# A change to a kernel

A Trainium2 kernel in raw Bass. Each change is traced through the code before it is run; then its result is given, and at the end why.

## The inputs

From the reference program:

~~~python
kernel_name = 'mk_macaron_d1_jaxref_r8_d6e7a3'
_drawn_inputs = setup_inputs
def setup_inputs(seed: int=0):
    np.random.seed(seed)
    _w = jnp.asarray
    def _L0_attn_setup():
        import jax, jax.numpy as jnp
        import numpy as np
        C = 128
        H = 16
        K = 2
        B, N = (4, 512)
        def _heads(t):
            shp = t.shape
            d = shp[-1] // H
            t = t.reshape(shp[:-1] + (H, d))
            return jnp.swapaxes(t, -2, -3)
        key = jax.random.key(seed)
        ks_ = jax.random.split(key, 12)
        s = 1.0 / np.sqrt(C)
        inp = {'x': jax.random.normal(ks_[0], (B, N, C), dtype=jnp.float32), 'Wq': jax.random.normal(ks_[1], (C, C), dtype=jnp.float32) * s, 'bq': jnp.zeros((C,), dtype=jnp.float32), 'Wk': jax.random.normal(ks_[2], (K, C, C), dtype=jnp.float32) * s, 'bk': jnp.zeros((K, C), dtype=jnp.float32), 'Wv': jax.random.normal(ks_[3], (K, C, C), dtype=jnp.float32) * s, 'bv': jnp.zeros((K, C), dtype=jnp.float32), 'Wo': jax.random.normal(ks_[4], (C, C), dtype=jnp.float32) * s, 'bo': jnp.zeros((C,), dtype=jnp.float32), 'ln_g': jnp.ones((C,), dtype=jnp.float32), 'ln_b': jnp.zeros((C,), dtype=jnp.float32)}
        return inp
    _L0_attn_in = _L0_attn_setup()
    def _L0_ffn_setup():
        import jax, jax.numpy as jnp
        import numpy as np
        B, T, DIM = (2, 256, 128)
        H, DH, E, K = (16, 64, 8, 2)
        key = jax.random.key(seed)
        ks = jax.random.split(key, 7)
        s = 0.02
        return {'x': jax.random.normal(ks[0], (B, T, DIM), jnp.float32), 'Wq': jax.random.normal(ks[1], (H, DH, DIM), jnp.float32) * s, 'Wk': jax.random.normal(ks[2], (H, DH, DIM), jnp.float32) * s, 'Wv': jax.random.normal(ks[3], (E, DH, DIM), jnp.float32) * s, 'Ws': jax.random.normal(ks[4], (H, E, DIM), jnp.float32) * s, 'Wd': jax.random.normal(ks[5], (H, E, DIM), jnp.float32) * s, 'Wo': jax.random.normal(ks[6], (E, DIM, DH), jnp.float32) * s}
    _L0_ffn_in = _L0_ffn_setup()
    _d = {'L0_attn_x': _L0_attn_in['x'], 'L0_attn_Wq': _L0_attn_in['Wq'], 'L0_attn_bq': _L0_attn_in['bq'], 'L0_attn_Wk': _L0_attn_in['Wk'], 'L0_attn_bk': _L0_attn_in['bk'], 'L0_attn_Wv': _L0_attn_in['Wv'], 'L0_attn_bv': _L0_attn_in['bv'], 'L0_attn_Wo': _L0_attn_in['Wo'], 'L0_attn_bo': _L0_attn_in['bo'], 'L0_attn_ln_g': _L0_attn_in['ln_g'], 'L0_attn_ln_b': _L0_attn_in['ln_b'], 'L0_ffn_Wq': _L0_ffn_in['Wq'], 'L0_ffn_Wk': _L0_ffn_in['Wk'], 'L0_ffn_Wv': _L0_ffn_in['Wv'], 'L0_ffn_Ws': _L0_ffn_in['Ws'], 'L0_ffn_Wd': _L0_ffn_in['Wd'], 'L0_ffn_Wo': _L0_ffn_in['Wo']}
    _x0 = _d['L0_attn_x']
    _d['L0_attn_x'] = jax.random.normal(jax.random.fold_in(jax.random.key(seed), 1), (32, 256, 128), dtype=_x0.dtype)
    del _x0
    return _d
def setup_inputs(seed=0):
    import zlib
    import numpy as np
    out = dict(_drawn_inputs(seed))
    spreads = {'L0_attn_bq': (0.0, 0.1),
     'L0_attn_bk': (0.0, 0.614),
     'L0_attn_bv': (0.0, 0.597),
     'L0_attn_bo': (0.0, 0.1),
     'L0_attn_ln_g': (1.0, 0.2),
     'L0_attn_ln_b': (0.0, 0.1)}
    factors = {'L0_ffn_Wq': 8.0,
     'L0_ffn_Wk': 8.0,
     'L0_ffn_Wv': 4.11,
     'L0_ffn_Ws': 5.856,
     'L0_ffn_Wd': 6.32,
     'L0_ffn_Wo': 4.148}
    for name, (base, spread) in spreads.items():
        noise = np.random.default_rng([zlib.crc32(name.encode()), seed]).standard_normal(out[name].shape)
        drawn = base * np.exp(spread * noise) if base else spread * noise
        out[name] = jnp.asarray(drawn.astype(out[name].dtype))
    for name, factor in factors.items():
        out[name] = (out[name] * factor).astype(out[name].dtype)
    return out
~~~

## The kernel

This version passes the check below. Parts that the changes do not touch are left out, as marked.

~~~python
from contextlib import ExitStack
import concourse.bass as bass
from concourse import mybir
F32 = mybir.dt.float32
F32R = mybir.dt.float32r
ALU = mybir.AluOpType
ACT = mybir.ActivationFunctionType
AX_X = mybir.AxisListType.X
P = 128
TK = 16
EPS = 1e-5
MISC = 3
XRING = 8
LOWEST = -3.0e38
WINDOWS = (4, 6, 1, 5)
def macaron_kernel(nc, x, WqT, WkT, WvT, WgT, WoT, aWq, aWkv, aWo, b_q, b_kv, b_o, ln_g, ln_b,
                   ident_d, order_d, delta_d, ramp_d, heads_d, out):
    NSEQ, T, C = x.shape
    NT = T // P
    E, DH = WoT.shape[1], WoT.shape[0]
    H = WqT.shape[1] // DH
    HP = H // 2
    NG = T // TK
    NP = 2 * NG
    G2 = 2 * E
    HR = P // G2
    R = H // HR
    QG = 4
    NC = NG // QG
    CH = 2
    NCH = HP // CH
    QRING = 3
    QSCALE = float(DH) ** -0.5
    SSCALE = (1.0 / 512.0) ** 2
    assert C == P and 2 * DH == P and TK * HP == P and TK * E == P and T == 2 * P and H == 16
    ctx = ExitStack()
    with ctx:
        def sb(name, shape, dtype=F32):
            return ctx.enter_context(nc.sbuf_tensor(name, shape, dtype))
        def pb(name, shape):
            return ctx.enter_context(nc.psum_tensor(name, shape, F32))
# ... lines 42 to 50 left out
        wo = sb("wo", [P, E, C])
# ... lines 52 to 59 left out
        X = sb("X", [P, XRING, NT, C])
        XN = sb("XN", [P, 2, NT, C])
        XNT = sb("XNT", [P, 3, T])
        XKT = sb("XKT", [P, 2, T])
        STAT = sb("STAT", [P, 3, NT, 6])
        MV = sb("MV", [P, 3, NT, 2])
        RSTD = sb("RSTD", [P, 3, NT])
        power = sb("power", [P, NT])
        LO = sb("LO", [P, 2, CH, T], F32R)
        QS = sb("QS", [P, QRING, CH, 2, T], F32R)
        KS = sb("KS", [P, QRING, CH, 2, T], F32R)
        KL = sb("KL", [P, QRING, CH, T], F32R)
        GE = sb("GE", [2 * G2, T, HP])
        GS = sb("GS", [P, NP, 2, E])
        F1 = sb("F1", [P, NP, 2, E])
        FW = sb("FW", [P, NP, 2, E])
        GM = sb("GM", [P, NP, 2, E])
        MAXV = sb("MAXV", [P, NP * 2])
        MAXR = sb("MAXR", [P, NP * 2])
        SG = sb("SG", [P, NP, E])
        MIX = sb("MIX", [P, 2, NG, E])
        MASK = sb("MASK", [P, 3, NP, E])
        PJ = sb("PJ", [DH, T, E])
        PR = sb("PR", [P, NG, DH])
        BLK = sb("BLK", [P, 2, QG * 2, TK * E])
        MT = sb("MT", [P, 2, NC, QG * HP])
        BT = sb("BT", [P, 2, 2, QG, P])
        VT = sb("VT", [P, T, HP])
        V = sb("V", [P, 2, NT, HP, P])
        PB = sb("PB", [P, 4, NT, T])
        PT = sb("PT", [P, 4, NT, T])
        NMAX = sb("NMAX", [P, 4, NT])
        SUM = sb("SUM", [P, 4, NT])
        RSUM = sb("RSUM", [P, 4, NT])
        AT = sb("AT", [P, 2, T, HP])
        AN = sb("AN", [P, 2, QG, P])
        OT = sb("OT", [P, E, T])
        KV = sb("KV", [P, NT, 4 * C])
        S0 = sb("S0", [P, C])
        ST = sb("ST", [P, C])
        AQ = sb("AQ", [P, T])
        AO = sb("AO", [P, NT, C])
        AON = sb("AON", [P, NT, C])
        AOT = sb("AOT", [P, T])
        psS = [pb(f"psS{i}", [P, NT, T]) for i in range(2)]
        psT = [pb(f"psT{i}", [P, NT, T]) for i in range(2)]
        psO = pb("psO", [P, T])
        psM = [pb(f"psM{i}", [P, 512]) for i in range(MISC)]
        count, handle = {}, {}
        def sem(name):
            handle[name] = ctx.enter_context(nc.semaphore(name))
            count[name] = 0
            return name
# ... lines 113 to 127 left out
        s_ptc = sem("s_ptc")
        s_pv = sem("s_pv")
        s_oc = sem("s_oc")
        s_fill = [sem(f"s_fill{i}") for i in range(MISC)]
        s_free = [sem(f"s_free{i}") for i in range(MISC)]
        queue = {"pe": [], "dve": [], "act": [], "pool": [], "sp": []}
        waited = {}
        def put(engine, step, waits=(), signal=None, by=1):
            for name, value in waits:
                if value > waited.get((engine, name), 0):
                    waited[engine, name] = value
                    queue[engine].append(("wait", name, value))
            queue[engine].append(("do", step, signal, by))
            if signal is not None:
                count[signal] += by
                return signal, count[signal]
        def play(engine, eng):
            for what in queue[engine]:
                if what[0] == "wait":
                    eng.wait_ge(handle[what[1]], what[2])
                else:
                    ins = what[1](eng)
                    if what[2] is not None:
                        ins.then_inc(handle[what[2]], what[3])
        def copy(engine, dst, src, waits, signal, scale=None):
            if engine == "act":
                return put("act", lambda e: e.activation(dst, src, ACT.Copy, scale=scale or 1.0),
                           waits, signal)
            if scale is None:
                return put("dve", lambda e: e.tensor_copy(dst, src), waits, signal)
            return put("dve", lambda e: e.tensor_scalar(dst, src, scale, None, ALU.mult), waits, signal)
        bank_at = [0]
        bank_free = [[] for _ in range(MISC)]
        def fill(steps, waits):
            b = bank_at[0] % MISC
            bank_at[0] += 1
            todo = steps(psM[b])
            for n, step in enumerate(todo):
                last = n == len(todo) - 1
                full = put("pe", step, list(waits) + bank_free[b] if n == 0 else (),
                           s_fill[b] if last else None)
            return b, full
        def drain(b, full, engine, dst, src, waits=(), scale=None):
            m = copy(engine, dst, src, [full, *waits], s_free[b], scale)
            bank_free[b] = [m]
            return m
        load = [0.0]
        def mm(dst, lhsT, rhs, start=True, stop=True):
            columns = max(64, rhs.free_size()) * (1 if lhsT.free_size() > DH else 0.5)
            load[0] += 4 * columns / 2400
            return lambda e: e.matmul(dst, lhsT, rhs, start=start, stop=stop)
        def tr(dst, src):
            k = src.shape[0]
            load[0] += 2 * P / 2400
            return lambda e: e.transpose(dst, src, ident[0:k, 0:k])
# ... lines 183 to 186 left out
        def load_x(s):
            waits = [stored[s - XRING]] if s >= XRING else []
            loaded_x[s] = put("sp", lambda e: e.dma_start(X[:, s % XRING], x[s].rearrange("(n p) c -> p n c", p=P)),
                              waits, s_x[s % XRING], 16)
        load_x(0)
        for dst, src in consts:
            put("sp", lambda e, d=dst, s=src: e.dma_start(d[:], s), (), s_const, 16)
        for half in range(2):
            put("sp", lambda e, h=half: e.dma_start(wo[h * DH:(h + 1) * DH], WoT), (), s_const, 16)
        for dst, src in ((bq, b_q), (lng, ln_g), (lnb, ln_b)):
            put("sp", lambda e, d=dst, s=src: e.dma_start(d[:, :], s.rearrange("(p a) -> p a", a=1)), (), s_const, 16)
        for dst, src in ((bkv, b_kv), (bo, b_o)):
# ... lines 199 to 204 left out
        powers = put("pool", lambda e: e.memset(power[:, :], -0.5), (), s_pool)
        def layernorm(k, src, dst, ready, dst_free):
            for n in range(NT):
                m = put("dve", lambda e, n=n: e.bn_stats(STAT[:, k, n, :], src(n)), ready, s_dve)
            for n in range(NT):
                m = put("dve", lambda e, n=n: e.bn_aggr(MV[:, k, n, :], STAT[:, k, n, :]), [m], s_dve)
            yield
            m = put("pool", lambda e: e.tensor_scalar(RSTD[:, k, :], MV[:, k, :, 1], EPS, None, ALU.add), [m], s_pool)
            m = put("pool", lambda e: e.tensor_tensor(RSTD[:, k, :], RSTD[:, k, :], power[:, :], ALU.pow), [m, powers], s_pool)
            yield
            for n in range(NT):
                m2 = put("dve", lambda e, n=n: e.tensor_scalar(dst(n), src(n), MV[:, k, n, 0:1], RSTD[:, k, n:n + 1],
                                                               ALU.subtract, ALU.mult), [m, *dst_free], s_dve)
            normed[k] = m2
        normed = {}
        x_ready = {}
        free = {}
        made = {}
        def transpose_tokens(k, src, dst):
            b, full = fill(lambda M: [tr(M[:, n * P:(n + 1) * P], src(n)) for n in range(NT)], [normed[k], const])
            return b, full
        stages = []
        clock = [0.0]
        sizes = {}
        class Background:
            LIGHT = 0.1
            def __init__(self, steps, kind, start, end):
                self.steps, self.kind, self.start, self.end = steps, kind, start, end
                self.size, self.at, self.done = sizes.get(kind, 20.0), 0.0, False
            def step(self):
                before = load[0]
                if next(self.steps, "end") == "end":
                    self.done = True
                    sizes[self.kind] = self.at
                self.at += load[0] - before + self.LIGHT
            def due(self, now):
                goal = self.size * (now - self.start) / (self.end - self.start)
                return not self.done and self.at < goal
            def finish(self):
                while not self.done:
                    self.step()
        def choose(p):
            m = made["GS", p]
            gall, f1, fw, gm = ([t[:, :, :, :].rearrange("p a b e -> p (a b) e") for t in (GS, F1, FW, GM)])
            shape = [P, 2 * NP, E]
            def over_e(t):
                return t[:, :].unsqueeze(2).to_broadcast(shape)
            ramps = ramp[:, :].unsqueeze(1).to_broadcast(shape)
            sig = put("act", lambda e: e.activation(SG[:, :, :], GS[:, :, 0, :], ACT.Exp, scale=-1.0),
                      [m, *free.get("SG", [])], s_act)
            yield
            def pick(values, m, chosen):
                m = put("dve", lambda e: e.tensor_reduce(MAXV[:, :], values, AX_X, ALU.max), [m], s_dve)
                yield
                m = put("dve", lambda e: e.tensor_tensor(fw, values, over_e(MAXV), ALU.is_equal), [m], s_dve)
                yield
                m = put("dve", lambda e: e.tensor_tensor(fw, fw, ramps, ALU.mult), [m], s_dve)
                yield
                m = put("dve", lambda e: e.tensor_reduce(MAXR[:, :], fw, AX_X, ALU.max), [m], s_dve)
                yield
                m = put("dve", lambda e: e.tensor_tensor(chosen, fw, over_e(MAXR), ALU.is_equal), [m], s_dve)
                made["pick"] = m
                yield
            yield from pick(gall, m, f1)
            m = put("dve", lambda e: e.scalar_tensor_tensor(gm, f1, LOWEST, gall, ALU.mult, ALU.add),
                    [made["pick"]], s_dve)
            yield from pick(gm, m, gm)
            m = made["pick"]
            put("dve", lambda e: e.tensor_tensor(MASK[:, p % 3, :, :], F1[:, :, 1, :], GM[:, :, 1, :], ALU.add),
                [m, *free.get(("MASK", p % 3), [])], s_dve)
            made["MASK", p] = (s_dve, count[s_dve])
            m = put("dve", lambda e: e.tensor_tensor(F1[:, :, 0, :], F1[:, :, 0, :], GM[:, :, 0, :], ALU.add), [m], s_dve)
            yield
            m2 = put("dve", lambda e: e.tensor_scalar(SG[:, :, :], SG[:, :, :], 1.0, None, ALU.add), [sig], s_dve)
            m2 = put("dve", lambda e: e.reciprocal(SG[:, :, :], SG[:, :, :]), [m2, m], s_dve)
            yield
            m = put("dve", lambda e: e.tensor_tensor(MIX[:, :, :, :].rearrange("p a g e -> p g a e"),
                                                     F1[:, :, 0, :].rearrange("p (g a) e -> p g a e", a=2),
                                                     SG[:, :, :].rearrange("p (g a) e -> p g a e", a=2), ALU.mult),
                    [m2], s_dve)
            free["SG"] = [m]
            free["GS"] = [m]
            yield
            mt = put("dve", lambda e: e.transpose(MT[:, :, :, :].rearrange("p a b c -> p (a b c)"),
                                                  MIX[:, :, :, :].rearrange("p a g e -> p (a g e)")),
                     [m, *free.get("MT", [])], s_dve)
            made["MT", p] = mt
            yield
            made["BT", p] = [value_blocks(c, mt) for c in range(2)]
        def norm(p, s):
            if s not in loaded_x:
                load_x(s)
            ready = x_ready.get(s, [loaded_x[s]])
            yield from layernorm(0, lambda n: X[:, s % XRING, n, :], lambda n: XN[:, 0, n, :], ready, free.get("XN0", []))
        def project(c, k):
            p, i = divmod(c, NCH)
            o, ring = p % 2, c % QRING
            w, xt, stack = ((wq, XNT, QS), (wk, XKT, KS))[k]
            both, lo = stack[:, ring, :, :, :], (LO[:, c % 2, :, :], KL[:, ring, :, :])[k]
            scale = (QSCALE, 1.0)[k]
            stack_free = free.get(("QK", ring), [])
            b, full = fill(lambda M: [mm(M[:, j * T:(j + 1) * T], w[:, (CH * i + j) * P:(CH * i + j + 1) * P], xt[:, o, :])
                                      for j in range(CH)], made["XT", p])
            free["XNT" if k == 0 else "XKT", o] = [full]
            src = psM[b][:, :].rearrange("p (j t) -> p j t", j=CH)
            m = put("act", lambda e: e.activation(both, src.unsqueeze(2).to_broadcast([P, CH, 2, T]), ACT.Copy, scale=scale),
                    [full, *stack_free], s_hi)
            low = put("dve", lambda e: e.scalar_tensor_tensor(lo, src, scale, both[:, :, 0, :].bitcast(F32), ALU.mult, ALU.subtract),
                      [m, *(stack_free if k else free.get(("LO", c % 2), []))], s_free[b])
            bank_free[b] = [low]
            for par in range(2):
                own, other = slice(par * DH, par * DH + DH), slice(DH - par * DH, 2 * DH - par * DH)
                moved = (LO[own, c % 2, :, :], both[own, :, par, :])[k]
                dma = put("sp", lambda e, par=par, other=other, moved=moved:
                          e.dma_start(both[other, :, par, :].bitcast(F32), moved.bitcast(F32)),
                          [low], s_move[2 * k + c % 2], 16)
            if k == 0:
                free["LO", c % 2] = [dma]
            made["QK"[k], c] = [low, dma]
        def prologue(p):
            o = p % 2
            b, full = transpose_tokens(0, lambda n: XN[:, 0, n, :], None)
            free["XN0"] = [full]
            xnt = drain(b, full, "act", XNT[:, o, :], psM[b][:, 0:T], free.get(("XNT", o), []))
            b, full = fill(lambda M: [(lambda e, n=n: e.transpose(M[:, n * P:(n + 1) * P], XN[:, 0, n, :], keyorder[:, :]))
                                      for n in range(NT)], [normed[0], const])
            free["XN0"] = [full]
            xkt = drain(b, full, "dve", XKT[:, o, :], psM[b][:, 0:T], free.get(("XKT", o), []))
            made["XT", p] = [xnt, xkt]
            yield
            b, full = fill(lambda M: [mm(M[:, r * T:(r + 1) * T], wg[:, r * P:(r + 1) * P], XNT[:, o, :])
                                      for r in range(R)], [xnt])
            for q in range(HR // 2):
                ge = drain(b, full, "act", GE[:, :, q::HR // 2].rearrange("p t r -> p r t"),
                           psM[b][q * 2 * G2:(q + 1) * 2 * G2, :].rearrange("p (r t) -> p r t", r=R), free.get("GE", []))
            yield
            pj = []
            for i in range(2):
                b, full = fill(lambda M: [mm(M[:, j * T:(j + 1) * T], wv[:, (2 * i + j) * P:(2 * i + j + 1) * P], XKT[:, o, :])
                                          for j in range(2)], [xkt])
                for half in range(2):
                    src = psM[b][half * DH:(half + 1) * DH, :].rearrange("p (j t) -> p j t", j=2)
                    dst = PJ[:, :, 4 * i + half:4 * i + half + 3:2].rearrange("p t j -> p j t")
                    m = drain(b, full, ("act", "dve")[i], dst, src, free.get("PJ", []))
                pj.append(m)
                yield
            for i in range(2):
                half = NG // 2
                b, full = fill(lambda M: [tr(M[:, g * DH:(g + 1) * DH],
                                             PJ[:, (i * half + g) * TK:(i * half + g + 1) * TK, :].rearrange("d t e -> d (t e)"))
                                          for g in range(half)], pj)
                pr = drain(b, full, "act", PR[:, i * half:(i + 1) * half, :],
                           psM[b][:, :].rearrange("p (g d) -> p g d", d=DH), free.get("PR", []))
                yield
            free["PJ"] = [full]
            made["PR", p] = pr
            b, full = fill(lambda M: [tr(M[:, g * 2 * G2:(g + 1) * 2 * G2], GE[:, g * TK:(g + 1) * TK, :].rearrange("p t h -> p (t h)"))
                                      for g in range(NG)], [ge])
            free["GE"] = [full]
            m = drain(b, full, "act", GS[:, :, :, :].rearrange("p a b e -> p (a b e)"), psM[b][:, :], free.get("GS", []))
            made["GS", p] = m
        def values(p):
            o, pr = p % 2, made["PR", p]
            mt = made["MT", p]
            bt = made["BT", p]
            for c in range(NC):
                b, full = fill(lambda M: [mm(M[par * DH:(par + 1) * DH, k * P:(k + 1) * P], PR[:, c * QG + k, :],
                                             BT[:, c % 2, par, k, :]) for k in range(QG) for par in range(2)], [bt[c], pr])
                free["BT", c % 2] = [full]
                free["PR"] = [full]
                if c + 2 < NC:
                    bt.append(value_blocks(c + 2, mt))
                made["VT", c] = drain(b, full, ("act", "dve")[c % 2], VT[:, c * QG * TK:(c + 1) * QG * TK, :],
                                      psM[b][:, :].rearrange("p (t h) -> p t h", h=HP), free.get("VT", []))
                yield
            free["MT"] = [bt[-1]]
            for i in range(4):
                jt, hp0 = i // 2, 4 * (i % 2)
                b, full = fill(lambda M: [tr(M[:, j * P:(j + 1) * P], VT[:, jt * P:(jt + 1) * P, hp0 + j]) for j in range(4)],
                               [made["VT", a] for a in range(NC)])
                made["V", p, i] = drain(b, full, ("act", "dve")[i % 2], V[:, o, jt, hp0:hp0 + 4, :],
                                        psM[b][:, :].rearrange("p (j t) -> p j t", j=4), free.get(("V", o), []))
                yield
            free["VT"] = [full]
        def value_blocks(b, ready):
            shape = [P, QG, TK, HP]
            d4 = delta[:, :].rearrange("p (t h) -> p t h", h=HP).unsqueeze(1).to_broadcast(shape)
            for par in range(2):
                dst = BT[:, b % 2, par, :, :].rearrange("p k (t h) -> p k t h", h=HP)
                gates = MT[:, par, b, :].rearrange("p (k h) -> p k h", h=HP).unsqueeze(2).to_broadcast(shape)
                m = put("pool", lambda e, dst=dst, gates=gates: e.tensor_tensor(dst, gates, d4, ALU.mult),
                        [ready, const, *free.get(("BT", b % 2), [])], s_blk)
            return m
        def blocks(c, gates, ready):
            shape = [P, QG * 2, TK, E]
            dst = BLK[:, c % 2, :, :].rearrange("p a (t e) -> p a t e", e=E)
            g4 = gates.unsqueeze(2).to_broadcast(shape)
            d4 = delta[:, :].rearrange("p (t e) -> p t e", e=E).unsqueeze(1).to_broadcast(shape)
            return put("pool", lambda e: e.tensor_tensor(dst, g4, d4, ALU.mult),
                       [ready, const, *free.get(("BLK", c % 2), [])], s_blk)
        def epilogue(p, s, attention):
            o = p % 2
            def mask_blocks(c):
                return blocks(c, MASK[:, p % 3, c * QG * 2:(c + 1) * QG * 2, :], made["MASK", p])
            blk = [mask_blocks(c) for c in range(2)]
            yield
            an = [None] * NC
            for c in range(NC + 1):
                if c < NC:
                    b, full = fill(lambda M: [tr(M[:, j * P:(j + 1) * P],
                                                 AT[:, o, (c * QG + j) * TK:(c * QG + j + 1) * TK, :].rearrange("p t h -> p (t h)"))
                                              for j in range(QG)], [made["AT", p]])
                    an[c] = drain(b, full, ("act", "dve")[c % 2], AN[:, c % 2, :, :],
                                  psM[b][:, :].rearrange("p (j t) -> p j t", j=QG), free.get(("AN", c % 2), []))
                    if c == NC - 1:
                        free["AT", o] = [full]
                    yield
                if c > 0:
                    a = c - 1
                    b, full = fill(lambda M: [mm(M[par * DH:(par + 1) * DH, g * P:(g + 1) * P],
                                                 AN[:, a % 2, g, par * DH:(par + 1) * DH], BLK[:, a % 2, 2 * g + par, :])
                                              for g in range(QG) for par in range(2)], [an[a], blk[a]])
                    free["AN", a % 2] = [full]
                    free["BLK", a % 2] = [full]
                    if a + 2 < NC:
                        blk.append(mask_blocks(a + 2))
                    n = QG * TK
                    made["OT", a] = drain(b, full, ("act", "dve")[a % 2],
                                          OT[:, :, a * n:(a + 1) * n].rearrange("p e t -> p t e"),
                                          psM[b][:, :].rearrange("p (t e) -> p t e", e=E), free.get("OT", []))
                    yield
            free["MASK", p % 3] = [blk[-1]]
            b, full = fill(lambda M: [mm(M[:, n * C:(n + 1) * C], OT[:, e, n * P:(n + 1) * P], wo[:, e, :], e == 0, e == E - 1)
                                      for n in range(NT) for e in range(E)], [made["OT", a] for a in range(NC)])
            free["OT"] = [full]
            xs = X[:, s % XRING, :, :].rearrange("p n c -> p (n c)")
            m = put("dve", lambda e, b=b: e.scalar_tensor_tensor(xs, psM[b][:, 0:NT * C], 0.5, xs, ALU.mult, ALU.add),
                    [full], s_free[b])
            bank_free[b] = [m]
            x_ready[s] = [m]
            yield
            if not attention:
                stored[s] = put("sp", lambda e: e.dma_start(out[s].rearrange("(n p) c -> p n c", p=P), X[:, s % XRING]),
                                [m], s_out, 16)
        def attend(s):
            xs = X[:, s % XRING, :, :].rearrange("p n c -> p (n c)")
            m, = x_ready[s]
            yield from layernorm(1, lambda n: X[:, s % XRING, n, :], lambda n: XN[:, 1, n, :], [m], free.get("XN1", []))
            yield
            b, full = transpose_tokens(1, lambda n: XN[:, 1, n, :], None)
            free["XN1"] = [full]
            xnt = drain(b, full, "act", XNT[:, 2, :], psM[b][:, 0:T], free.get("XNT1", []))
            yield
            for n in range(NT):
                b, full = fill(lambda M: [mm(M[:, :], XNT[:, 2, n * P:(n + 1) * P], awkv[:, :])], [xnt, resid])
                kv = put("dve", lambda e, b=b, n=n: e.tensor_tensor(KV[:, n, :], psM[b][:, :], bkv[:, :], ALU.add),
                         [full, *free.get("KV", [])], s_free[b])
                bank_free[b] = [kv]
                yield
            b, full = fill(lambda M: [mm(M[:, 0:T], awq[:, :], XNT[:, 2, :])], [xnt, resid])
            free["XNT1"] = [full]
            aq = put("dve", lambda e, b=b: e.tensor_scalar(AQ[:, :], psM[b][:, 0:T], bq[:, 0:1], None, ALU.add),
                     [full, *free.get("AQ", [])], s_free[b])
            bank_free[b] = [aq]
            yield
            b, full = fill(lambda M: [mm(M[:, k * C:(k + 1) * C], KV[:, n, k * C:(k + 1) * C], KV[:, n, (2 + k) * C:(3 + k) * C],
                                         n == 0, n == NT - 1) for k in range(2) for n in range(NT)], [kv])
            free["KV"] = [full]
            m = put("dve", lambda e, b=b: e.scalar_tensor_tensor(S0[:, :], psM[b][:, 0:C], SSCALE, headmask[:, :],
                                                                 ALU.mult, ALU.mult), [full], s_dve)
            m = put("dve", lambda e, b=b: e.tensor_tensor(ST[:, :], psM[b][:, C:2 * C], S0[:, :], ALU.mult),
                    [m, *free.get("ST", [])], s_free[b])
            bank_free[b] = [m]
            yield
            b, full = fill(lambda M: [mm(M[:, n * C:(n + 1) * C], AQ[:, n * P:(n + 1) * P], ST[:, :]) for n in range(NT)],
                           [aq, m])
            free["ST"] = free["AQ"] = [full]
            m = drain(b, full, "act", AO[:, :, :], psM[b][:, 0:NT * C].rearrange("p (n c) -> p n c", n=NT),
                      free.get("AO", []))
            yield
            yield from layernorm(2, lambda n: AO[:, n, :], lambda n: AON[:, n, :], [m], free.get("AON", []))
            free["AO"] = [normed[2]]
            yield
            b, full = transpose_tokens(2, lambda n: AON[:, n, :], None)
            free["AON"] = [full]
            m = put("dve", lambda e, b=b: e.tensor_scalar(AOT[:, :], psM[b][:, 0:T], lng[:, 0:1], lnb[:, 0:1], ALU.mult, ALU.add),
                    [full, *free.get("AOT", [])], s_free[b])
            bank_free[b] = [m]
            yield
            b, full = fill(lambda M: [mm(M[:, n * C:(n + 1) * C], AOT[:, n * P:(n + 1) * P], awo[:, :]) for n in range(NT)], [m])
            free["AOT"] = [full]
            m = put("dve", lambda e, b=b: e.tensor_tensor(xs, psM[b][:, 0:NT * C], xs, ALU.add), [full], s_free[b])
            bank_free[b] = [m]
            xn = X[:, s % XRING, :, :]
            m = put("pool", lambda e: e.tensor_tensor(xn, xn, bo[:, :].unsqueeze(1).to_broadcast([P, NT, C]), ALU.add),
                    [m], s_pool)
            x_ready[s] = [m]
# ... lines 502 to 505 left out
        ptb_free = [[] for _ in range(4)]
        maxed, normed_head, copied = {}, {}, {}
        exped = {}
        def scores(n):
            p, h = divmod(n, H)
            par, r, c, j = h % 2, n % 4, n // (2 * CH), h // 2 % CH
            ring, own = c % QRING, slice(par * DH, par * DH + DH)
            for it in range(NT):
                q = QS[:, ring, j, par, it * P:(it + 1) * P]
                put("pe", lambda e, it=it, q=q: e.matmul(psS[n % 2][:, it, :], q, KS[:, ring, j, par, :], start=True, stop=False),
                    [*made["Q", c], *made["K", c], *score_free[n % 2]] if it == 0 else ())
                m = put("pe", lambda e, it=it, q=q: e.matmul(psS[n % 2][:, it, :], q[own], KL[own, ring, j, :], start=False, stop=True),
                        (), s_score if it == NT - 1 else None)
            if h % (2 * CH) == 2 * CH - 1:
                free["QK", ring] = [m]
            maxed[n] = put("dve", lambda e: e.tensor_reduce(NMAX[:, r, :], psS[n % 2][:, :, :], AX_X, ALU.max, negate=True),
                           [m], s_max)
        def exponentials(n):
            r = n % 4
            for it in range(NT):
                m = put("act", lambda e, it=it: e.activation(PB[:, r, it, :], psS[n % 2][:, it, :], ACT.Exp,
                                                            bias=NMAX[:, r, it:it + 1], accum_out=SUM[:, r, it:it + 1]),
                        [maxed[n], *pb_free[r]], s_exp)
            score_free[n % 2] = exped[n] = [m]
        def normalise(n):
            r = n % 4
            m = put("dve", lambda e: e.reciprocal(RSUM[:, r, :], SUM[:, r, :]), exped[n], s_rsum)
            for it in range(NT):
                m2 = put("dve", lambda e, it=it: e.tensor_scalar(PB[:, r, it, :], PB[:, r, it, :], RSUM[:, r, it:it + 1],
                                                                 None, ALU.mult), [m], s_norm)
            normed_head[n] = m2
        def turn(n):
            r = n % 4
            steps = [tr(psT[n % 2][:, jt, it * P:(it + 1) * P], PB[:, r, it, jt * P:(jt + 1) * P])
                     for it in range(NT) for jt in range(NT)]
            for k, step in enumerate(steps):
                m = put("pe", step, [normed_head[n], *pt_free[n % 2]] if k == 0 else (), s_pt if k == 3 else None)
            pb_free[r] = [m]
            m = copy("act", PT[:, n % 4, :, :], psT[n % 2][:, :, :], [m, *ptb_free[n % 4]], s_ptc)
            pt_free[n % 2] = [m]
            copied[n] = m
        def product(n):
            p, h = divmod(n, H)
            o, hp = p % 2, h // 2
            vs = [made["V", p, 2 * jt + hp // 4] for jt in range(NT)]
            for jt in range(NT):
                for par in range(2):
                    first = jt == par == 0
                    last = jt == NT - 1 and par == 1
                    m = put("pe", mm(psO[par * DH:(par + 1) * DH, :], V[:, o, jt, hp, par * DH:(par + 1) * DH],
                                     PT[:, (n + par) % 4, jt, :], jt == 0, jt == NT - 1),
                            [copied[n], copied[n + 1], *vs, *o_free] if first else (), s_pv if last else None)
            ptb_free[n % 4] = ptb_free[(n + 1) % 4] = [m]
            if h == H - 2:
                free["V", o] = [m]
            m = put("act", lambda e: e.activation(AT[:, o, :, hp], psO[:, :], ACT.Copy), [m, *free.get(("AT", o), [])], s_oc)
            o_free[:] = [m]
            made["AT", p] = m
        LEAD = 4
        order = [(s, True) for s in range(min(LEAD, NSEQ))]
        for s in range(NSEQ):
            order.append((s, False))
            if s + LEAD < NSEQ:
                order.append((s + LEAD, True))
        if NSEQ < LEAD:
            raise ValueError("too few sequences")
        for first in (norm(0, order[0][0]), prologue(0), choose(0), values(0), norm(1, order[1][0])):
            for _ in first:
                pass
        total = len(order) * H
        for c in range(2):
            for k in range(2):
                project(c, k)
        scores(0)
        exponentials(0)
        W = WINDOWS
        def finish(kind):
            for w in stages:
                if w.kind == kind:
                    w.finish()
        for n in range(total + 5):
            clock[0] = n
            p, h = divmod(n, H)
            if h == 0 and p + 1 < len(order):
                stages.append(Background(prologue(p + 1), "prologue", n, n + W[0]))
            if h == W[0] and p + 1 < len(order):
                finish("prologue")
                stages.append(Background(choose(p + 1), "choose", n, n + W[1]))
            if h == W[0] + W[1] and p + 1 < len(order):
                finish("choose")
                stages.append(Background(values(p + 1), "values", n + W[2], n + W[2] + W[3]))
            if h == H - 4 and p + 2 < len(order):
                finish("attend")
                stages.append(Background(norm(p + 2, order[p + 2][0]), "norm", n, n + 3))
            if h == 0 and 2 <= p and order[p - 2][1]:
                stages.append(Background(attend(order[p - 2][0]), "attend", n, n + H - 5))
            if h == 3 and 0 < p <= len(order):
                stages.append(Background(epilogue(p - 1, *order[p - 1]), order[p - 1][1], n, n + H - 3.75))
            def background(now):
                while any([w.due(now) for w in stages]):
                    for w in list(stages):
                        if w.due(now):
                            w.step()
            if n + 1 < total:
                if (n + 1) % H == 0:
                    for w in stages:
                        w.finish()
                    stages.clear()
                scores(n + 1)
            c = (n + 6) // (2 * CH)
            if 2 <= c < total // (2 * CH) and (n + 6) % (2 * CH) < 2:
                project(c, (n + 6) % 2)
            background(n + 0.25)
            if n < total:
                normalise(n)
            background(n + 0.5)
            if n + 1 < total:
                exponentials(n + 1)
            if 2 <= n <= total + 1:
                turn(n - 2)
            background(n + 0.75)
            if n >= 4 and (n - 4) % 2 == 0 and n - 4 < total:
                product(n - 4)
            background(n + 1)
        for w in stages:
            w.finish()
        queue["sp"].append(("wait", s_out, count[s_out]))
        block = ctx.enter_context(nc.Block())
        @block.sync
        def _(eng):
            play("sp", eng)
        @block.tensor
        def _(eng):
            play("pe", eng)
        @block.vector
        def _(eng):
            play("dve", eng)
        @block.scalar
        def _(eng):
            play("act", eng)
        @block.gpsimd
        def _(eng):
            play("pool", eng)
def kernel(**inputs):
# ... lines 650 to 683 left out
    args = [nc.dram_tensor(f"in_{k}", v.shape, mybir.dt.from_np(v.dtype), kind="ExternalInput").ap()
            for k, v in arrays.items()]
    out = nc.dram_tensor("out", x.shape, F32, kind="ExternalOutput").ap()
# ... lines 687 to 690 left out
~~~

## The check

Each version is built for the chip and then run in the instruction-level simulator with its race detector on. The run must end, and the outputs must be finite and agree with the reference within bounds. A version can fail by a data race, a semaphore race, a deadlock, NaN or inf, wrong values, a read of memory that it has not written, or a refusal by the build. The simulator fills memory that was never written with NaN and refuses most reads of bytes that still belong to an earlier tile.

## Change 1, to the kernel above

~~~diff
--- before.py
+++ after.py
@@ -12,7 +12,12 @@
 MISC = 3
 XRING = 8
 LOWEST = -3.0e38
-WINDOWS = (4, 6, 1, 5)
+SPANS = {"prologue": (0, 4), "choose": (4, 10), "values": (11, 15.9), "attend": (0, 11), "norm": (12, 15), "epilogue": (3, 15.3)}
+TURN = "SCNETP"
+COPIES = {"XNT": "a", "XKT": "v", "GE": "a", "PJ": "av", "PR": "aa", "GS": "a", "VT": "avav", "V": "avav", "AN": "avav",
+          "OT": "avav", "AX": "a", "AO": "a", "PT": "aaaa", "AT": "a"}
+LIGHT = 0.1
+TLAG = 2
 def macaron_kernel(nc, x, WqT, WkT, WvT, WgT, WoT, aWq, aWkv, aWo, b_q, b_kv, b_o, ln_g, ln_b,
                    ident_d, order_d, delta_d, ramp_d, heads_d, out):
     NSEQ, T, C = x.shape
@@ -149,6 +154,8 @@
                     ins = what[1](eng)
                     if what[2] is not None:
                         ins.then_inc(handle[what[2]], what[3])
+        def on(what, k=0):
+            return {"a": "act", "v": "dve"}[COPIES[what][k % len(COPIES[what])]]
         def copy(engine, dst, src, waits, signal, scale=None):
             if engine == "act":
                 return put("act", lambda e: e.activation(dst, src, ACT.Copy, scale=scale or 1.0),
@@ -227,7 +234,6 @@
         clock = [0.0]
         sizes = {}
         class Background:
-            LIGHT = 0.1
             def __init__(self, steps, kind, start, end):
                 self.steps, self.kind, self.start, self.end = steps, kind, start, end
                 self.size, self.at, self.done = sizes.get(kind, 20.0), 0.0, False
@@ -236,7 +242,7 @@
                 if next(self.steps, "end") == "end":
                     self.done = True
                     sizes[self.kind] = self.at
-                self.at += load[0] - before + self.LIGHT
+                self.at += load[0] - before + LIGHT
             def due(self, now):
                 goal = self.size * (now - self.start) / (self.end - self.start)
                 return not self.done and self.at < goal
@@ -325,17 +331,17 @@
             o = p % 2
             b, full = transpose_tokens(0, lambda n: XN[:, 0, n, :], None)
             free["XN0"] = [full]
-            xnt = drain(b, full, "act", XNT[:, o, :], psM[b][:, 0:T], free.get(("XNT", o), []))
+            xnt = drain(b, full, on("XNT"), XNT[:, o, :], psM[b][:, 0:T], free.get(("XNT", o), []))
             b, full = fill(lambda M: [(lambda e, n=n: e.transpose(M[:, n * P:(n + 1) * P], XN[:, 0, n, :], keyorder[:, :]))
                                       for n in range(NT)], [normed[0], const])
             free["XN0"] = [full]
-            xkt = drain(b, full, "dve", XKT[:, o, :], psM[b][:, 0:T], free.get(("XKT", o), []))
+            xkt = drain(b, full, on("XKT"), XKT[:, o, :], psM[b][:, 0:T], free.get(("XKT", o), []))
             made["XT", p] = [xnt, xkt]
             yield
             b, full = fill(lambda M: [mm(M[:, r * T:(r + 1) * T], wg[:, r * P:(r + 1) * P], XNT[:, o, :])
                                       for r in range(R)], [xnt])
             for q in range(HR // 2):
-                ge = drain(b, full, "act", GE[:, :, q::HR // 2].rearrange("p t r -> p r t"),
+                ge = drain(b, full, on("GE"), GE[:, :, q::HR // 2].rearrange("p t r -> p r t"),
                            psM[b][q * 2 * G2:(q + 1) * 2 * G2, :].rearrange("p (r t) -> p r t", r=R), free.get("GE", []))
             yield
             pj = []
@@ -345,7 +351,7 @@
                 for half in range(2):
                     src = psM[b][half * DH:(half + 1) * DH, :].rearrange("p (j t) -> p j t", j=2)
                     dst = PJ[:, :, 4 * i + half:4 * i + half + 3:2].rearrange("p t j -> p j t")
-                    m = drain(b, full, ("act", "dve")[i], dst, src, free.get("PJ", []))
+                    m = drain(b, full, on("PJ", i), dst, src, free.get("PJ", []))
                 pj.append(m)
                 yield
             for i in range(2):
@@ -353,7 +359,7 @@
                 b, full = fill(lambda M: [tr(M[:, g * DH:(g + 1) * DH],
                                              PJ[:, (i * half + g) * TK:(i * half + g + 1) * TK, :].rearrange("d t e -> d (t e)"))
                                           for g in range(half)], pj)
-                pr = drain(b, full, "act", PR[:, i * half:(i + 1) * half, :],
+                pr = drain(b, full, on("PR"), PR[:, i * half:(i + 1) * half, :],
                            psM[b][:, :].rearrange("p (g d) -> p g d", d=DH), free.get("PR", []))
                 yield
             free["PJ"] = [full]
@@ -361,7 +367,7 @@
             b, full = fill(lambda M: [tr(M[:, g * 2 * G2:(g + 1) * 2 * G2], GE[:, g * TK:(g + 1) * TK, :].rearrange("p t h -> p (t h)"))
                                       for g in range(NG)], [ge])
             free["GE"] = [full]
-            m = drain(b, full, "act", GS[:, :, :, :].rearrange("p a b e -> p (a b e)"), psM[b][:, :], free.get("GS", []))
+            m = drain(b, full, on("GS"), GS[:, :, :, :].rearrange("p a b e -> p (a b e)"), psM[b][:, :], free.get("GS", []))
             made["GS", p] = m
         def values(p):
             o, pr = p % 2, made["PR", p]
@@ -374,7 +380,7 @@
                 free["PR"] = [full]
                 if c + 2 < NC:
                     bt.append(value_blocks(c + 2, mt))
-                made["VT", c] = drain(b, full, ("act", "dve")[c % 2], VT[:, c * QG * TK:(c + 1) * QG * TK, :],
+                made["VT", c] = drain(b, full, on("VT", c), VT[:, c * QG * TK:(c + 1) * QG * TK, :],
                                       psM[b][:, :].rearrange("p (t h) -> p t h", h=HP), free.get("VT", []))
                 yield
             free["MT"] = [bt[-1]]
@@ -382,7 +388,7 @@
                 jt, hp0 = i // 2, 4 * (i % 2)
                 b, full = fill(lambda M: [tr(M[:, j * P:(j + 1) * P], VT[:, jt * P:(jt + 1) * P, hp0 + j]) for j in range(4)],
                                [made["VT", a] for a in range(NC)])
-                made["V", p, i] = drain(b, full, ("act", "dve")[i % 2], V[:, o, jt, hp0:hp0 + 4, :],
+                made["V", p, i] = drain(b, full, on("V", i), V[:, o, jt, hp0:hp0 + 4, :],
                                         psM[b][:, :].rearrange("p (j t) -> p j t", j=4), free.get(("V", o), []))
                 yield
             free["VT"] = [full]
@@ -414,7 +420,7 @@
                     b, full = fill(lambda M: [tr(M[:, j * P:(j + 1) * P],
                                                  AT[:, o, (c * QG + j) * TK:(c * QG + j + 1) * TK, :].rearrange("p t h -> p (t h)"))
                                               for j in range(QG)], [made["AT", p]])
-                    an[c] = drain(b, full, ("act", "dve")[c % 2], AN[:, c % 2, :, :],
+                    an[c] = drain(b, full, on("AN", c), AN[:, c % 2, :, :],
                                   psM[b][:, :].rearrange("p (j t) -> p j t", j=QG), free.get(("AN", c % 2), []))
                     if c == NC - 1:
                         free["AT", o] = [full]
@@ -429,20 +435,21 @@
                     if a + 2 < NC:
                         blk.append(mask_blocks(a + 2))
                     n = QG * TK
-                    made["OT", a] = drain(b, full, ("act", "dve")[a % 2],
+                    made["OT", a] = drain(b, full, on("OT", a),
                                           OT[:, :, a * n:(a + 1) * n].rearrange("p e t -> p t e"),
                                           psM[b][:, :].rearrange("p (t e) -> p t e", e=E), free.get("OT", []))
                     yield
             free["MASK", p % 3] = [blk[-1]]
-            b, full = fill(lambda M: [mm(M[:, n * C:(n + 1) * C], OT[:, e, n * P:(n + 1) * P], wo[:, e, :], e == 0, e == E - 1)
-                                      for n in range(NT) for e in range(E)], [made["OT", a] for a in range(NC)])
+            for n in range(NT):
+                b, full = fill(lambda M: [mm(M[:, 0:C], OT[:, e, n * P:(n + 1) * P], wo[:, e, :], e == 0, e == E - 1)
+                                          for e in range(E)], [made["OT", a] for a in range(NC)])
+                xs = X[:, s % XRING, n, :]
+                m = put("dve", lambda e, b=b, xs=xs: e.scalar_tensor_tensor(xs, psM[b][:, 0:C], 0.5, xs, ALU.mult, ALU.add),
+                        [full], s_free[b])
+                bank_free[b] = [m]
+                yield
             free["OT"] = [full]
-            xs = X[:, s % XRING, :, :].rearrange("p n c -> p (n c)")
-            m = put("dve", lambda e, b=b: e.scalar_tensor_tensor(xs, psM[b][:, 0:NT * C], 0.5, xs, ALU.mult, ALU.add),
-                    [full], s_free[b])
-            bank_free[b] = [m]
             x_ready[s] = [m]
-            yield
             if not attention:
                 stored[s] = put("sp", lambda e: e.dma_start(out[s].rearrange("(n p) c -> p n c", p=P), X[:, s % XRING]),
                                 [m], s_out, 16)
@@ -453,7 +460,7 @@
             yield
             b, full = transpose_tokens(1, lambda n: XN[:, 1, n, :], None)
             free["XN1"] = [full]
-            xnt = drain(b, full, "act", XNT[:, 2, :], psM[b][:, 0:T], free.get("XNT1", []))
+            xnt = drain(b, full, on("AX"), XNT[:, 2, :], psM[b][:, 0:T], free.get("XNT1", []))
             yield
             for n in range(NT):
                 b, full = fill(lambda M: [mm(M[:, :], XNT[:, 2, n * P:(n + 1) * P], awkv[:, :])], [xnt, resid])
@@ -479,7 +486,7 @@
             b, full = fill(lambda M: [mm(M[:, n * C:(n + 1) * C], AQ[:, n * P:(n + 1) * P], ST[:, :]) for n in range(NT)],
                            [aq, m])
             free["ST"] = free["AQ"] = [full]
-            m = drain(b, full, "act", AO[:, :, :], psM[b][:, 0:NT * C].rearrange("p (n c) -> p n c", n=NT),
+            m = drain(b, full, on("AO"), AO[:, :, :], psM[b][:, 0:NT * C].rearrange("p (n c) -> p n c", n=NT),
                       free.get("AO", []))
             yield
             yield from layernorm(2, lambda n: AO[:, n, :], lambda n: AON[:, n, :], [m], free.get("AON", []))
@@ -541,7 +548,7 @@
             for k, step in enumerate(steps):
                 m = put("pe", step, [normed_head[n], *pt_free[n % 2]] if k == 0 else (), s_pt if k == 3 else None)
             pb_free[r] = [m]
-            m = copy("act", PT[:, n % 4, :, :], psT[n % 2][:, :, :], [m, *ptb_free[n % 4]], s_ptc)
+            m = copy(on("PT", n), PT[:, n % 4, :, :], psT[n % 2][:, :, :], [m, *ptb_free[n % 4]], s_ptc)
             pt_free[n % 2] = [m]
             copied[n] = m
         def product(n):
@@ -558,7 +565,7 @@
             ptb_free[n % 4] = ptb_free[(n + 1) % 4] = [m]
             if h == H - 2:
                 free["V", o] = [m]
-            m = put("act", lambda e: e.activation(AT[:, o, :, hp], psO[:, :], ACT.Copy), [m, *free.get(("AT", o), [])], s_oc)
+            m = copy(on("AT"), AT[:, o, :, hp], psO[:, :], [m, *free.get(("AT", o), [])], s_oc)
             o_free[:] = [m]
             made["AT", p] = m
         LEAD = 4
@@ -578,55 +585,60 @@
                 project(c, k)
         scores(0)
         exponentials(0)
-        W = WINDOWS
         def finish(kind):
             for w in stages:
                 if w.kind == kind:
                     w.finish()
+        def background(now):
+            while any([w.due(now) for w in stages]):
+                for w in list(stages):
+                    if w.due(now):
+                        w.step()
+        def begin(kind, steps, n):
+            first, last = SPANS[kind]
+            stages.append(Background(steps, kind, n, n + last - first))
         for n in range(total + 5):
             clock[0] = n
             p, h = divmod(n, H)
-            if h == 0 and p + 1 < len(order):
-                stages.append(Background(prologue(p + 1), "prologue", n, n + W[0]))
-            if h == W[0] and p + 1 < len(order):
+            more = p + 1 < len(order)
+            if h == SPANS["prologue"][0] and more:
+                begin("prologue", prologue(p + 1), n)
+            if h == SPANS["choose"][0] and more:
                 finish("prologue")
-                stages.append(Background(choose(p + 1), "choose", n, n + W[1]))
-            if h == W[0] + W[1] and p + 1 < len(order):
+                begin("choose", choose(p + 1), n)
+            if h == SPANS["values"][0] and more:
                 finish("choose")
-                stages.append(Background(values(p + 1), "values", n + W[2], n + W[2] + W[3]))
-            if h == H - 4 and p + 2 < len(order):
+                begin("values", values(p + 1), n)
+            if h == SPANS["attend"][0] and 2 <= p and order[p - 2][1]:
+                begin("attend", attend(order[p - 2][0]), n)
+            if h == SPANS["norm"][0] and p + 2 < len(order):
                 finish("attend")
-                stages.append(Background(norm(p + 2, order[p + 2][0]), "norm", n, n + 3))
-            if h == 0 and 2 <= p and order[p - 2][1]:
-                stages.append(Background(attend(order[p - 2][0]), "attend", n, n + H - 5))
-            if h == 3 and 0 < p <= len(order):
-                stages.append(Background(epilogue(p - 1, *order[p - 1]), order[p - 1][1], n, n + H - 3.75))
-            def background(now):
-                while any([w.due(now) for w in stages]):
-                    for w in list(stages):
-                        if w.due(now):
-                            w.step()
-            if n + 1 < total:
-                if (n + 1) % H == 0:
-                    for w in stages:
+                begin("norm", norm(p + 2, order[p + 2][0]), n)
+            if h == SPANS["epilogue"][0] and 0 < p <= len(order):
+                begin("epilogue", epilogue(p - 1, *order[p - 1]), n)
+            if (n + 1) % H == 0:
+                for w in stages:
+                    if w.kind != "epilogue" and w.kind != "norm" and w.kind != "values":
                         w.finish()
-                    stages.clear()
-                scores(n + 1)
-            c = (n + 6) // (2 * CH)
-            if 2 <= c < total // (2 * CH) and (n + 6) % (2 * CH) < 2:
-                project(c, (n + 6) % 2)
-            background(n + 0.25)
-            if n < total:
-                normalise(n)
-            background(n + 0.5)
-            if n + 1 < total:
-                exponentials(n + 1)
-            if 2 <= n <= total + 1:
-                turn(n - 2)
-            background(n + 0.75)
-            if n >= 4 and (n - 4) % 2 == 0 and n - 4 < total:
-                product(n - 4)
-            background(n + 1)
+            for k, what in enumerate(TURN):
+                if what == "S" and n + 1 < total:
+                    scores(n + 1)
+                c, phase = divmod(n + 6, 2 * CH)
+                if what == "C" and 2 <= c < total // (2 * CH) and phase < 2:
+                    project(c, phase)
+                if what == "N" and n < total:
+                    normalise(n)
+                if what == "E" and n + 1 < total:
+                    exponentials(n + 1)
+                if what == "T" and TLAG <= n < total + TLAG:
+                    turn(n - TLAG)
+                if what == "P" and n >= TLAG + 2 and (n - TLAG) % 2 == 0 and n - TLAG - 2 < total:
+                    product(n - TLAG - 2)
+                background(n + (k + 1) / len(TURN))
+            if (n + 1) % H == 0:
+                for w in stages:
+                    w.finish()
+                stages.clear()
         for w in stages:
             w.finish()
         queue["sp"].append(("wait", s_out, count[s_out]))
~~~

### Trace

1. The hunks in order.
   - Constants: `WINDOWS` becomes `SPANS`, `TURN`, `COPIES`, `LIGHT`, `TLAG`.
   - `on(what, k)` picks "act" or "dve"; `Background.LIGHT` becomes the global.
   - Drains of XNT, XKT, GE, PJ, PR, GS, VT, V, AN, OT, the attention XNT slot 2 and AO, plus the PT and AT copies, take their engine from `on`.
   - The output projection in `epilogue` becomes two fills, one per `n`, each into `psM[b][:, 0:C]`, with its own `X` update and a yield.
   - The main loop is rebuilt: `begin`, SPANS starts, a TURN loop, and later finishing of epilogue, norm and values.

2. Engines through `on`. XNT, GE, GS, AX, AO and AT give "a". XKT gives "v". PJ "av" indexed by `i` gives act, dve as before. VT, V, AN and OT "avav" give act on even and dve on odd indices, matching `("act", "dve")[c % 2]`. PR uses k=0, so act both times. PT "aaaa" is act. No engine changes, so no Pool or DMA operand touches PSUM. The AT copy is now `copy("act", ...)`, an ACT.Copy with scale 1.0 on `s_oc`: the same arithmetic and signal. Every key exists, and `on` is defined before any generator runs.

3. Late binding in the split projection. Does `lambda M: [... n ...]` see a wrong `n`? `fill` calls `steps(psM[b])` at once, so `mm` receives concrete slices within the same trip. The DVE lambda binds `b=b, xs=xs`. The earlier `n = QG * TK` is simply overwritten. Correct values are used in both trips.

4. Arithmetic and bank use. Trip n=0: eight matmuls, start at e=0, stop at e=7, into columns 0:128 of one bank. Trip n=1 goes to the next bank in the rotation, or a later one if another stage filled meanwhile. Each fill first waits `bank_free[b]`, and `bank_free[b] = [m]` is written before the yield, so an interleaved fill cannot take an undrained bank. The Trainium skill says a `first_mm` clears the written bits of its whole bank on the touched quadrants; only one accumulation group is open there. The update `xs = 0.5*ps + xs` on [128,128] is the old [128,256] one in halves; its single PSUM input is legal on VectorE.

5. Completion of both halves of X. Is `x_ready[s] = [m]` enough when m is only the n=1 update, on another `s_free`? Both updates sit on the DVE queue in order n=0, n=1. The Trainium skill states that VectorE is strict FIFO, and the awaited event is the later instruction's completion, not its issue. For the store, SP waits for n=1's signal; the earlier DVE write precedes it in that in-order pipeline. `attend` reads X by `bn_stats` on DVE after the same wait. The suspicion does not produce an unordered read, though this is the newest dependence on engine order in the change. Likewise `free["OT"]` keeps the second `full`: PE matmuls start and complete in program order, so the first group's reads of OT are over.

6. Turn order. Old: S C, N, E T, P, with background between groups. New: S, C, N, E, T, P with background after each, at n+1/6 to n+1. The foreground order is identical. `turn(n-2)` runs for 2 <= n < total+2, as before. `product(n-4)` needs n >= 4, even, n-4 < total: as before. With 64 passes total is 1024, and the loop reaches n=1028. The last product, for heads 1022 and 1023, comes at n=1026; `epilogue(63)` begins at n=1027 and is finished after the loop. `project` still takes c with phases 0 and 1.

7. Can any wait look forward? `put` turns waits into values already counted, so every wait refers to an instruction already queued in one global order. Changing the interleave cannot form a cycle; no deadlock follows. The question left is whether a writer is queued before the reader whose `free` entry it needs.

8. The boundary n = 16p+15. Prologue, choose and attend are finished first; epilogue, norm and values only after TURN. What runs in that TURN: `scores(16p+16)`, `project` with n+6 = 16p+21, c = 4(p+1)+1, phase 1, then normalise, exponentials, turn(16p+13). No product, since n is odd. Scores needs Q and K of c = 4(p+1), projected at n = 16p+10 and 16p+11. Projection needs `made["XT", p+1]`, ready when `finish("prologue")` ran at h=4. None needs V, X, XN or OT from the three late stages. They are finished before the next iteration opens prologue(p+2), which uses `normed[0]`, and attend, which uses `x_ready`. Closed by the last `(n + 1) % H == 0` block.

9. Values and V. `values(p+1)` begins at h=11, after `finish("choose")`, so `made["MT"]` and `made["BT"]` exist. It overwrites V slot (p+1)%2, last read by product head 14 of pass p-1, queued at n=16p+2, where `free["V", o]` is set; 2 < 11. Its first use is product at n=16(p+1)+4, after the boundary.

10. AT and epilogue. `made["AT", p-1]` is complete at n=16p+2; epilogue starts at h=3. AT is rewritten by pass p+1 at n=16p+20, after `free["AT", o]` was set by the forced finish at 16p+15. MASK slot (p+1)%3: choose(p+1) overwrites what epilogue(p-2) read in segment p-1, already finished. These close.

11. Attend before norm. For s=0: T is pass 0, epilogue in segment 1, attend in segment 2 from h=0, `finish("attend")` at h=12, then norm(4) for (0, False) reads `x_ready[0]`. For s=31: T at pass 59, attend in segment 61, norm(63) in segment 61 at h=12. At p=64 `order[62]` is False, so no attend opens. In order at both ends.

12. X ring and SP. `load_x(8)` comes in segment 11 at h=12, waiting `stored[0]`, put by the epilogue of pass 4 in segment 5. In general the store is six segments earlier, so the dictionary entry exists. The load remains at the first norm step and that segment's store at the epilogue's end near h=15, so their planned windows barely move. Several stores share `s_out`, and the final wait takes the full count.

13. Weighing. The engine choices are unchanged, the foreground order is unchanged, and every delayed stage still closes before its consumer opens. Left-out lines are mainly semaphore names and constants, and no new access needs them. The riskiest new access is the store or layernorm of X after waiting only on the n=1 update; it closes on VectorE's strict FIFO, with `x_ready[s] = [m]` naming the later instruction. The forecast is a pass.

Verdict before the run: it passes the check (chance of passing: 90 in 100).

### Result

The version passed the check.

## Why change 1 passed

A near version failed with a data race:

~~~text
PsumBankConflict: PSUM bank conflict (core 0): PE WRITE(psM1) and the earlier DVE READ(psM1) both use PSUM bank 6, partitions 0-31, and nothing orders them: the earlier instruction is DVE instruction #353 and engine PE is only synchronized with DVE instructions through #348.
Prior Instruction I-31056 : DVE TensorCopy wait:S[s_fill1]>=37 out=[dt.float32@VT_set+512:[[2048, 128], [1, 512]]] in=[dt.float32@psM1_set:[[512, 128], [1, 512]]]  update:S[s_free1]++1
[cut]
~~~

From that version to this one:

~~~diff
--- before.py
+++ after.py
@@ -441,18 +441,14 @@
                     yield
             free["MASK", p % 3] = [blk[-1]]
-            b, full = fill(lambda M: [mm(M[:, 0:C], OT[:, e, 0:P], wo[:, e, :], e == 0, e == E - 1) for e in range(E)],
-                           [made["OT", a] for a in range(NC)])
-            yield
-            for n in range(1, NT):
-                for e in range(E):
-                    full = put("pe", mm(psM[b][:, n * C:(n + 1) * C], OT[:, e, n * P:(n + 1) * P], wo[:, e, :], e == 0, e == E - 1),
-                               (), s_fill[b] if e == E - 1 else None)
+            for n in range(NT):
+                b, full = fill(lambda M: [mm(M[:, 0:C], OT[:, e, n * P:(n + 1) * P], wo[:, e, :], e == 0, e == E - 1)
+                                          for e in range(E)], [made["OT", a] for a in range(NC)])
+                xs = X[:, s % XRING, n, :]
+                m = put("dve", lambda e, b=b, xs=xs: e.scalar_tensor_tensor(xs, psM[b][:, 0:C], 0.5, xs, ALU.mult, ALU.add),
+                        [full], s_free[b])
+                bank_free[b] = [m]
+                yield
             free["OT"] = [full]
-            xs = X[:, s % XRING, :, :].rearrange("p n c -> p (n c)")
-            m = put("dve", lambda e, b=b: e.scalar_tensor_tensor(xs, psM[b][:, 0:NT * C], 0.5, xs, ALU.mult, ALU.add),
-                    [full], s_free[b])
-            bank_free[b] = [m]
             x_ready[s] = [m]
-            yield
             if not attention:
                 stored[s] = put("sp", lambda e: e.dma_start(out[s].rearrange("(n p) c -> p n c", p=P), X[:, s % XRING]),
~~~

The risky place is the output projection in `epilogue`, which now yields between its two halves while only `MISC = 3` banks rotate through `fill`. What keeps it right is that each trip does a whole fill, queues its DVE update on `s_free[b]`, and runs `bank_free[b] = [m]` before `yield`. Any stage resumed at that yield whose `fill` takes this bank waits for that update before it writes the bank.

The near version yielded after the first `fill` with no reader queued and `bank_free[b]` still holding the previous drain. Other stages could take the same `b`, fill it and queue a drain. On resuming, it wrote `psM[b][:, n * C:(n + 1) * C]` with `()` as waits. The message fits: a PE write to psM1 against the earlier DVE TensorCopy that drains psM1 into VT (instruction #353), with PE synchronized with DVE only through #348. VT is filled by `values`, so that stage likely took the bank during the yield. The message does not name the PE instruction's source line.

The deciding rule is in the code: a bank's release entry must be current before control leaves the stage. The Trainium skill adds that two engines on one bank and quadrant at once collide.

The trace in hindsight. Step 4 decided it: `bank_free[b] = [m]` "is written before the yield, so an interleaved fill cannot take an undrained bank", which is the property the near version lacked.

Step 12 is right in "that segment's store at the epilogue's end near h=15, so their planned windows barely move": the old epilogue span was `n + H - 3.75` from h=3, an end at 15.25, against 15.3 now, so the claim holds. 

The result settles, for the simulator, the doubt in step 5 about waiting only on the n=1 update; it settles nothing about the chip. Step 13's remark on left-out lines cannot be checked from the printed code.

To carry over. When a change adds a yield inside a stage that shares rotating PSUM banks, check that the bank's reader is queued and its release entry updated before the yield, and that no later write to that bank skips the wait.
